# A change to a kernel

A Trainium2 kernel in raw Bass. Each change is traced through the code before it is run; then its result is given, and at the end why.

## The inputs

From the reference program:

~~~python
kernel_name = 'mk_flamingo_gated_d1_seqx_r8_a0ae12'
~~~

The reference program's inputs, by name, type and shape:

~~~text
x: float32 [16, 64, 256]
ctx_2048: float32 [16, 64, 256]
g_xattn: float32 [1]
g_ffn: float32 [1]
L0_xattn_Wq: float32 [64, 64]
L0_xattn_bq: float32 [64]
L0_xattn_Wk: float32 [64, 64]
L0_xattn_bk: float32 [64]
L0_xattn_Wv: float32 [64, 64]
L0_xattn_bv: float32 [64]
L0_xattn_Wo: float32 [64, 64]
L0_xattn_bo: float32 [64]
L0_ffn_w_gating: float32 [2, 256, 1024]
L0_ffn_w_linear: float32 [1024, 256]
~~~

## The kernel

This version passes the check below. Parts that the changes do not touch are left out, as marked.

~~~python
from contextlib import ExitStack
import numpy as np
import concourse.bass as bass
from concourse import mybir
ALU = mybir.AluOpType
ACT = mybir.ActivationFunctionType
AX = mybir.AxisListType
F32 = mybir.dt.float32
BF16 = mybir.dt.bfloat16
I32 = mybir.dt.int32
I16 = mybir.dt.int16
B, CH, T = 16, 64, 256
H, D = 8, 8
HID = 1024
P = 128
TILES = B // 2
UNITS = 2 * H
KC = T // P
EPS = 1e-5
SCORE_SCALE = 1.0 / float(np.sqrt(np.float32(D)))
Q_TERMS = (0, 0, 0, 1, 1, 2)
K_TERMS = (0, 1, 2, 0, 1, 0)
TERMS = len(Q_TERMS)
MAX_ROW = 64
F_CH = HID // P
PAIRS = F_CH // 2
ROWS = TILES * P
HALF = ROWS // 2
HEAD_ORDER = (0, 2, 4, 6, 1, 3, 5, 7)
E4M3_MAGIC = 1.5 * 2.0 ** 20
E4M3_MIN_NORMAL = 2.0 ** -6
F32_EXPONENT = 0x7F800000
BF16_EXPONENT = 0x7F80
BF16_ONES = 1.0 + 0x3F80 / 2.0 ** 23
def rope_tables():
    theta = (1.0 / np.float32(10000.0) ** (np.arange(0, D // 2, 2, dtype=np.float32) / np.float32(D // 2)))
    angle = np.arange(T, dtype=np.float32)[None, :] * theta.astype(np.float32)[:, None]
    cos, sin = np.ones((D, T), np.float32), np.zeros((D, T), np.float32)
    for d in range(D // 2):
        cos[d] = np.cos(angle[d % 2])
        sin[d] = np.sin(angle[d % 2]) * (-1.0 if d < 2 else 1.0)
    return np.tile(cos, (P // D, 1)), np.tile(sin, (P // D, 1))
def rope_partner():
    d = np.arange(CH) % D
    return np.arange(CH) - d + np.where(d < D // 2, (d + 2) % 4, d)
def flamingo_layer(nc, x, ctx, g_xattn, g_ffn, w_heads, b_heads, wo_bv, w_gating, w_linear, cos_sin, ident, out):
    x_tiles = x.rearrange("(s i) c t -> s c i t", s=2)
    ctx_tiles = ctx.rearrange("(s i) c t -> s c i t", s=2)
    out_tiles = out.rearrange("(s i) c t -> s c i t", s=2)
    parts_dram = nc.dram_tensor("parts_dram", (2, 2, P, TERMS, T), BF16, kind="Internal").ap()
    max_dram = nc.dram_tensor("max_dram", (2, 2, 2, UNITS, P), BF16, kind="Internal").ap()
    with ExitStack() as stack:
        def sb(name, shape, dt):
            return stack.enter_context(nc.sbuf_tensor(name, shape, dt))
        def sem(name):
            return stack.enter_context(nc.semaphore(name))
        x_sb = sb("x_sb", [P, TILES * T], F32)
        xn_sb = sb("xn_sb", [P, TILES * T], F32)
        ctx_sb = sb("ctx_sb", [P, TILES * T], F32)
        ctx_v = [sb(f"ctx_v{p}", [P, T], F32) for p in range(2)]
        w_proj = sb("w_proj", [P, 5 * P], F32)
        w_out = sb("w_out", [P, CH + 1], F32)
        w_o, bv_sb = w_out[:, 0:CH], w_out[:, CH:CH + 1]
        rope_sb = sb("rope_sb", [P, 2, T], F32)
        ident_f = sb("ident_f", [P, P], F32)
        ident_b = sb("ident_b", [P, P], BF16)
# ... lines 67 to 85 left out
        parts = sb("parts", [P, 3, 2 * T], BF16)
        q_exp = [sb(f"q_exp{p}", [P, UNITS * T], BF16) for p in range(2)]
        k_exp = [sb(f"k_exp{p}", [P, UNITS * T], BF16) for p in range(2)]
        v_ext = [sb(f"v_ext{p}", [P, KC * 2 * H, 32], F32) for p in range(2)]
        max_cols = sb("max_cols", [P, 2, UNITS], F32)
        max_parts = sb("max_parts", [P, 2, 2, UNITS], BF16)
        max_rows = sb("max_rows", [2 * UNITS, 2, P], BF16)
        probs = sb("probs", [P, 8, KC * T], F32)
        o_t = sb("o_t", [P, 2, T], F32)
# ... lines 95 to 108 left out
        gelu_b = sb("gelu_b", [P, 2, 2 * HALF], BF16)
        up_b = sb("up_b", [P, 2, 2 * HALF], BF16)
        act_b = sb("act_b", [P, 2, 2 * HALF], BF16)
        act_pow = sb("act_pow", [P, 2, 2 * HALF], BF16)
        act_sum = sb("act_sum", [P, 2, 2 * HALF], F32)
        act8 = sb("act8", [P, 2 * F_CH * HALF], BF16)
        ffn_b = sb("ffn_b", [P, TILES * T], BF16)
        def bank(name):
            return stack.enter_context(nc.psum_tensor(name, [P, 512], F32))
        exp_ps = [bank(f"exp_ps{n}") for n in range(2)]
        max_ps = [bank(f"max_ps{n}") for n in range(2)]
        pv_ps = [bank(f"pv_ps{n}") for n in range(2)]
        misc_a = bank("misc_a")
        misc_b = bank("misc_b")
        ffn_ps = (max_ps, exp_ps)
        turned_max = misc_a[0:2 * UNITS, 0:P // 2].bitcast(BF16)
        last_ps = (pv_ps[1], misc_b, exp_ps[0], exp_ps[1])
        def pair(buffer, slot):
            return buffer[:, slot]
        def turned_rows(bank):
            return bank[:].bitcast(BF16).rearrange("p (c r) -> p c r", c=KC)
        x0_loaded = sem("x0_loaded")
        x_loaded = sem("x_loaded")
        w_loaded = sem("w_loaded")
        consts_loaded = sem("consts_loaded")
        g_loaded = sem("g_loaded")
        wts_loaded = sem("wts_loaded")
        wts_pow = sem("wts_pow")
        wts_sum = sem("wts_sum")
        wts_ready = sem("wts_ready")
        zeroed_v = sem("zeroed_v")
        zeroed_p = sem("zeroed_p")
        gates_ready = sem("gates_ready")
        bias_done = sem("bias_done")
        ln1 = sem("ln1")
        xn_ready = sem("xn_ready")
        ctx0_loaded = sem("ctx0_loaded")
        ctx_loaded = sem("ctx_loaded")
        ctx_v_loaded = [sem(f"ctx_v_loaded{p}") for p in range(2)]
        proj_done = sem("proj_done")
        rope_done = sem("rope_done")
        v_done = sem("v_done")
        v_ready = sem("v_ready")
        cos_done = sem("cos_done")
        sin_done = sem("sin_done")
        qk_ready = sem("qk_ready")
        part0_ready = sem("part0_ready")
        left_ready = sem("left_ready")
        part1_ready = sem("part1_ready")
        part2_ready = sem("part2_ready")
        parts_stored = sem("parts_stored")
        expanded = [sem(f"expanded{s}") for s in range(2)]
        max_done = sem("max_done")
        reduced = sem("reduced")
        maxt_done = sem("maxt_done")
        maxpart_ready = sem("maxpart_ready")
        maxrow_ready = sem("maxrow_ready")
        max_stored = [sem(f"max_stored{s}") for s in range(2)]
        max_loaded = [sem(f"max_loaded{s}") for s in range(2)]
        scores_done = sem("scores_done")
        exp_done = sem("exp_done")
        pv_done = sem("pv_done")
        ot_ready = sem("ot_ready")
        inv_ready = sem("inv_ready")
        scaled = sem("scaled")
        onorm_ready = sem("onorm_ready")
        wo_done = sem("wo_done")
        y_ready = sem("y_ready")
        x1_ready = sem("x1_ready")
        ln2 = sem("ln2")
        xn2_ready = sem("xn2_ready")
        xn2_summed = sem("xn2_summed")
        xnb_ready = sem("xnb_ready")
# ... lines 182 to 191 left out
        W_DMAS = 5
        CONST_DMAS = 5
        PARTS_STORED = 6 * 16
        EXPANDED = 3 * 16
        NEWTON_STEPS = 3
        LN_STEPS = 6 + 4 * NEWTON_STEPS
        def wait(eng, s, count):
            if isinstance(count, int) and count <= 0:
                return
            eng.wait_ge(s, count)
        def cols(i, n):
            return bass.ds(i * n, n)
        def run_steps(eng, step):
            def one(k, known):
                step(k, known % 2, *(0 <= known + ahead < TILES for ahead in (3, 2, 1, 0, -1)))
            for k in range(-3, 1):
                one(k, k)
            with eng.Fori(1, TILES - 4, 2) as k:
                one(k, 1)
                one(k + 1, 2)
            for k in range(TILES - 3, TILES):
                one(k, k)
        def is_step(k, *steps):
            return isinstance(k, int) and k in steps
        def rsqrt_start(eng, s, count, moments, norm):
            value, half, y, _ = norm
            eng.tensor_scalar(value, moments, EPS, None, ALU.add).then_inc(s, 1)
            eng.tensor_scalar(half, moments, EPS, -0.5, ALU.add, ALU.mult).then_inc(s, 1)
            eng.wait_ge(s, count + 1)
            eng.tensor_scalar(y.bitcast(I32), value.bitcast(I32), 1, None, ALU.logical_shift_right).then_inc(s, 1)
            eng.wait_ge(s, count + 3)
            eng.tensor_scalar(y.bitcast(I32), y.bitcast(I32), -1.0, float(0x5F3759DF), ALU.mult, ALU.add).then_inc(s, 1)
        def rsqrt_newton(eng, s, count, norm):
            _, half, y, work = norm
            eng.wait_ge(s, count)
            if y.shape[1] == 1:
                eng.scalar_tensor_tensor(work, y, y, half, ALU.mult, ALU.mult).then_inc(s, 1)
                eng.wait_ge(s, count + 1)
            else:
                eng.tensor_tensor(work, y, y, ALU.mult).then_inc(s, 1)
                eng.wait_ge(s, count + 1)
# ... lines 233 to 238 left out
        def _(sp):
            def load_tiles(dst, src, first, last, loaded):
                for s in range(2):
                    sp.dma_start(dst[64 * s:64 * s + 64, first * T:last * T].rearrange("c (i t) -> c i t", t=T),
                                 src[s][:, first:last, :]).then_inc(loaded, 16)
            load_tiles(x_sb, x_tiles, 0, 1, x0_loaded)
            load_tiles(ctx_sb, ctx_tiles, 0, 1, ctx0_loaded)
            load_tiles(x_sb, x_tiles, 1, TILES, x_loaded)
            load_tiles(ctx_sb, ctx_tiles, 1, TILES, ctx_loaded)
            for n, g in enumerate((g_xattn, g_ffn)):
                sp.dma_start(gates[:, n:n + 1], g.broadcast_to((P, 1))).then_inc(g_loaded, 16)
# ... lines 250 to 253 left out
            def fetch_ctx(i, p):
                wait(sp, v_done, i - 1)
                for s in range(2):
                    src = ctx_tiles[s][:, bass.ds(i, 1), :].rearrange("c i t -> c (i t)")
                    sp.dma_start(ctx_v[p][64 * s:64 * s + 64, :], src).then_inc(ctx_v_loaded[p], 16)
            def max_trip(i, p, s):
                sp.wait_ge(maxrow_ready, 2 * i + s + 1)
                sp.dma_start(q_exp[p][MAX_ROW:MAX_ROW + 2, s * H * T:(s + 1) * H * T],
                             max_rows[:, s]).then_inc(max_loaded[s], 16)
            def send_out(i, p):
                part_sems = (part0_ready, part1_ready, part2_ready)
                for part, (first, count) in enumerate(((0, 3), (3, 2), (5, 1))):
                    sp.wait_ge(part_sems[part], i + 1)
                    src = parts[:, part:part + 1, 0:T].broadcast_to((P, count, T))
                    sp.dma_start(parts_dram[p, 0][:, first:first + count, :], src).then_inc(parts_stored, 16)
                for first, count in ((0, 3), (3, 2), (5, 1)):
                    sp.dma_start(parts_dram[p, 1][:, first:first + count, :],
                                 parts[:, 0:count, T:2 * T]).then_inc(parts_stored, 16)
            def bring_in(i, p, s):
                wait(sp, scores_done, UNITS * (i - 2) + H * (s + 1))
                if is_step(i, 1):
                    sp.wait_ge(max_done, H * s + 1)
                side = slice(s * H * T, (s + 1) * H * T)
                sp.dma_start(q_exp[p][MAX_ROW:MAX_ROW + 2, side], zero_rows[:]).then_inc(expanded[s], 16)
                sp.wait_ge(parts_stored, PARTS_STORED * (i + 1))
                for n, dst in enumerate((q_exp[p], k_exp[p])):
                    src = parts_dram[p, n][64 * s:64 * s + 64].rearrange("(u d) a t -> (d a) u t", d=D)
                    sp.dma_start(dst[0:TERMS * D, side].rearrange("r (u t) -> r u t", t=T),
                                 src).then_inc(expanded[s], 16)
            def step(k, par, project, split, maxima, exps, finish):
                if maxima:
                    bring_in(k + 1, 1 - par, 1)
                if exps:
                    max_trip(k, par, 1)
                if split:
# ... lines 289 to 291 left out
                    fetch_ctx(k + 2, par)
                    send_out(k + 2, par)
                    bring_in(k + 2, par, 0)
                if maxima:
                    max_trip(k + 1, 1 - par, 0)
            run_steps(sp, step)
            for i in range(TILES):
# ... lines 299 to 304 left out
        def _(pool):
# ... lines 306 to 311 left out
            def load_weights(n):
                wait(pool, wts_sum, n)
                if n < 2:
                    src = w_gating[n].rearrange("(c p) f -> p c f", p=P)
                    stage = w_stage[:].rearrange("p (c f) -> p c f", c=KC)
                else:
                    src = w_linear.rearrange("(f p) t -> p f t", p=P)
                    stage = w_stage[:].rearrange("p (f t) -> p f t", t=T)
                pool.dma_start(stage, src).then_inc(wts_loaded, 16)
            def add_weights(n):
                pool.wait_ge(wts_pow, 2 * n + 2)
                wait(pool, wts_ready, n)
                nc.gpsimd.tensor_tensor(w_sum[:], w_stage[:], w_pow[:], ALU.add).then_inc(wts_sum, 1)
            def round_weights(n):
                pool.wait_ge(wts_sum, n + 1)
                nc.gpsimd.tensor_tensor((w_gate8, w_up8, w_down8)[n][:], w_sum[:], w_pow[:],
                                        ALU.subtract).then_inc(wts_ready, 1)
            def split_parts(i):
                pool.wait_ge(qk_ready, i + 1)
                pool.wait_ge(part0_ready, i + 1)
                wait(pool, part2_ready, i)
                wait(pool, part1_ready, i)
                nc.gpsimd.tensor_tensor(left1[:], qk[:], parts[:, 0, :], ALU.subtract).then_inc(left_ready, 1)
                pool.wait_ge(left_ready, i + 1)
                pool.wait_ge(part1_ready, i + 1)
                nc.gpsimd.tensor_tensor(parts[:, 2, :], left1[:], parts[:, 1, :],
                                        ALU.subtract).then_inc(part2_ready, 1)
            def of_both(t):
                return t.rearrange("p (n t) -> p n t", n=2)
            table = [rope_sb[:, n:n + 1, :].broadcast_to((P, 2, T)) for n in range(2)]
            def rotate_by_cos(i):
                pool.wait_ge(rope_done, 4 * i + 2)
                wait(pool, qk_ready, i)
                nc.gpsimd.tensor_tensor(of_both(by_cos[:]), of_both(rope_a[:]), table[0],
                                        ALU.mult).then_inc(cos_done, 1)
            def rotate_by_sin(i):
                pool.wait_ge(rope_done, 4 * i + 4)
                nc.gpsimd.tensor_tensor(of_both(by_sin[:]), of_both(rope_b[:]), table[1],
                                        ALU.mult).then_inc(sin_done, 1)
                wait(pool, left_ready, i)
                wait(pool, part0_ready, i)
                pool.wait_ge(cos_done, i + 1)
                pool.wait_ge(sin_done, i + 1)
                nc.gpsimd.tensor_tensor(qk[:], by_cos[:], by_sin[:], ALU.add).then_inc(qk_ready, 1)
            norm2_ap = [n[:] for n in norm2]
            def second_newton(i):
                _, half, y, work = norm2_ap
                for n in range(NEWTON_STEPS):
                    base = LN_STEPS * i + 6 + 4 * n
                    pool.wait_ge(ln2, base)
                    nc.gpsimd.tensor_tensor(work, y, y, ALU.mult).then_inc(ln2, 1)
                    pool.wait_ge(ln2, base + 1)
                    nc.gpsimd.tensor_tensor(work, work, half, ALU.mult).then_inc(ln2, 1)
                    pool.wait_ge(ln2, base + 2)
                    nc.gpsimd.tensor_tensor(work, work, one_and_half[:], ALU.add).then_inc(ln2, 1)
                    pool.wait_ge(ln2, base + 3)
                    nc.gpsimd.tensor_tensor(y, work, y, ALU.mult).then_inc(ln2, 1)
            def residual(i):
                pool.wait_ge(y_ready, i + 1)
                nc.gpsimd.tensor_tensor(x_sb[:, cols(i, T)], x_sb[:, cols(i, T)], attn_y[:],
                                        ALU.add).then_inc(x1_ready, 1)
            def round_second(i):
                pool.wait_ge(xn2_ready, 3 * i + 3)
                wait(pool, xnb_ready, i)
                nc.gpsimd.tensor_tensor(xn2_sum[:], xn2[:], xn2_pow[:], ALU.add).then_inc(xn2_summed, 1)
                pool.wait_ge(xn2_summed, i + 1)
                nc.gpsimd.tensor_tensor(xn_b[:, cols(i, T)], xn2_sum[:], xn2_pow[:],
                                        ALU.subtract).then_inc(xnb_ready, 1)
            load_weights(0)
            pool.wait_ge(zeroed_p, 4)
            pool.wait_ge(w_loaded, 16 * W_DMAS)
            def step(k, par, project, split, maxima, exps, finish):
                if split:
                    split_parts(k + 2)
                if finish:
                    residual(k - 1)
                    if project:
                        rotate_by_cos(k + 3)
                    second_newton(k - 1)
                    if project:
                        rotate_by_sin(k + 3)
                    round_second(k - 1)
                elif project:
                    rotate_by_cos(k + 3)
                    rotate_by_sin(k + 3)
                for n, (add_in, round_in) in enumerate(((-2, -1), (TILES - 3, TILES - 3), (TILES - 1, TILES - 1))):
                    if is_step(k, add_in):
                        add_weights(n)
                        if n < 2:
                            load_weights(n + 1)
                    if is_step(k, round_in):
                        round_weights(n)
            run_steps(pool, step)
            residual(TILES - 1)
            def round_hidden(m, slot):
                pool.wait_ge(act_ready, 4 * m + 4)
                nc.gpsimd.tensor_tensor(act8[:, bass.ds(m * 2 * HALF, 2 * HALF)], pair(act_sum, slot),
                                        pair(act_pow, slot), ALU.subtract).then_inc(act8_ready, 1)
# ... lines 410 to 419 left out
        def _(act):
            act.wait_ge(zeroed_v, 1)
            w_blocks = w_proj[:].rearrange("c (n d) -> c n d", d=P)
            for s in range(2):
                act.dma_start(w_blocks[64 * s:64 * s + 64, :, 64 * s:64 * s + 64], w_heads).then_inc(w_loaded, 16)
            for s in range(2):
                act.dma_start(b_proj[64 * s:64 * s + 64, :], b_heads).then_inc(w_loaded, 16)
            act.dma_start(rope_sb[:], cos_sin).then_inc(w_loaded, 16)
            act.wait_ge(w_loaded, 16 * W_DMAS)
            def take_bias():
                act.wait_ge(g_loaded, 32)
                nc.scalar.activation(tanh_g[:], gates[:], ACT.Tanh).then_inc(gates_ready, 1)
                act.wait_ge(gates_ready, 1)
                act.wait_ge(bias_done, 1)
                nc.scalar.activation(out_bias[:], misc_b[:, 0:1], ACT.Identity, bias=b_proj[:, 4:5]).then_inc(
                    gates_ready, 1)
                act.wait_ge(gates_ready, 2)
                nc.scalar.activation(gated_bo[:], out_bias[:], ACT.Copy, scale=tanh_g[:, 0:1]).then_inc(
                    gates_ready, 1)
            def take_rope(i, direct):
                src, dst = (misc_b, rope_a) if direct else (misc_a, rope_b)
                act.wait_ge(proj_done, 2 * i + (1 if direct else 2))
                wait(act, cos_done if direct else sin_done, i)
                for n in range(2):
                    b = 2 * n + (0 if direct else 1)
                    nc.scalar.activation(dst[:, n * T:(n + 1) * T], src[:, n * T:(n + 1) * T], ACT.Identity,
                                         bias=b_proj[:, b:b + 1]).then_inc(rope_done, 1)
            def take_v(i, p):
                act.wait_ge(v_done, i + 1)
                wait(act, pv_done, 4 * (i - 1))
                dst = v_ext[p][:].rearrange("p (m b) r -> p m b r", b=2)
                src = misc_b[:, 0:2 * P].rearrange("p (m b d) -> p m b d", b=2, d=D)
                for hl in range(2):
                    nc.scalar.copy(dst[:, :, hl, hl * D:(hl + 1) * D], src[:, :, hl, :]).then_inc(v_ready, 1)
            def take_part0(i):
                act.wait_ge(qk_ready, i + 1)
                wait(act, parts_stored, PARTS_STORED * i)
                wait(act, part2_ready, i)
                nc.scalar.copy(parts[:, 0, :], qk[:]).then_inc(part0_ready, 1)
            def take_part1(i):
                act.wait_ge(left_ready, i + 1)
                nc.scalar.copy(parts[:, 1, :], left1[:]).then_inc(part1_ready, 1)
            def take_y(i):
                act.wait_ge(wo_done, i + 1)
                wait(act, x1_ready, i)
                if is_step(i, 0):
                    act.wait_ge(gates_ready, 3)
                nc.scalar.activation(attn_y[:], misc_a[:, 0:T], ACT.Identity, bias=gated_bo[:],
                                     scale=tanh_g[:, 0:1]).then_inc(y_ready, 1)
            def take_max(i, s):
                act.wait_ge(maxt_done, 2 * i + s + 1)
                wait(act, max_loaded[s], 16 * i)
                nc.scalar.copy(max_rows[:, s], turned_max).then_inc(maxrow_ready, 1)
            def take_turned(n, bank, first, count):
                act.wait_ge(xt_done, n + 1)
                at = slice(first % 4 * P, (first % 4 + count) * P)
                nc.scalar.copy(xn_t[:, first // 4, :, at], turned_rows(bank)[:, :, at]).then_inc(xt_ready, 1)
            def step(k, par, project, split, maxima, exps, finish):
                for u in range(UNITS):
                    if exps:
                        act.wait_ge(scores_done, UNITS * k + u + 1)
                        wait(act, pv_done, 4 * k + u // 4 - 1)
                        nc.scalar.activation(probs[:, u % 8, :], exp_ps[u % 2][:], ACT.Exp,
                                             scale=SCORE_SCALE).then_inc(exp_done, 1)
                    if u == 2 and exps:
                        take_max(k, 1)
                    if u == 1 and split:
                        take_part0(k + 2)
                    if u == 4 and split:
                        take_part1(k + 2)
                    if u == 5 and is_step(k, -2):
                        take_bias()
                    if u == 6 and maxima:
                        take_v(k + 1, 1 - par)
                    if u == 7 and finish:
                        take_y(k - 1)
                    if u == 9 and project:
                        take_rope(k + 3, True)
                    if u == 10 and maxima:
                        take_max(k + 1, 0)
                    if u == 13 and project:
                        take_rope(k + 3, False)
                    if u == 12 and is_step(k, TILES - 2):
                        take_turned(0, misc_b, 0, 4)
            run_steps(act, step)
            def gelu(j, slot, chunk):
                act.wait_ge(up_done, j + 1)
                at = slice(chunk * HALF, (chunk + 1) * HALF)
                nc.scalar.activation(gelu_b[:, slot, at], ffn_ps[chunk][0][:], ACT.Gelu_apprx_tanh).then_inc(
                    gelu_ready, 1)
                nc.scalar.copy(up_b[:, slot, at], ffn_ps[chunk][1][:]).then_inc(gelu_ready, 1)
            def take_down(i, bank):
                act.wait_ge(down_done, i + 1)
                nc.scalar.copy(ffn_b[:, cols(i, T)], bank[:, 0:T]).then_inc(ffnb_ready, 1)
            def gelu_pair(m, slot):
                wait(act, act_ready, 4 * (m - 2) + 1)
                for chunk in range(2):
                    gelu(2 * m + chunk, slot, chunk)
            for m in range(PAIRS):
# ... lines 519 to 521 left out
                if m == 1:
                    take_turned(1, misc_b, TILES // 2, TILES // 2 - 1)
            take_turned(2, misc_a, TILES - 1, 1)
            with act.Fori(PAIRS, 2 * PAIRS - 1, 2) as m:
                for slot in range(2):
# ... lines 527 to 531 left out
        def _(dve):
            nc.vector.memset(w_proj[:], 0.0).then_inc(zeroed_v, 1)
            nc.vector.memset(w_out[:], 0.0).then_inc(zeroed_v, 1)
            def first_norm(first, count, base):
# ... lines 536 to 543 left out
                rsqrt_start(dve, ln1, base + 2 * count, moments[:, first:first + count, 1], norm)
                steps = 2 if count == 1 else 3
                for n in range(NEWTON_STEPS):
                    rsqrt_newton(dve, ln1, base + 2 * count + 4 + steps * n, norm)
                base += 2 * count + 4 + steps * NEWTON_STEPS
                dve.wait_ge(ln1, base)
                for i in tiles:
                    nc.vector.tensor_scalar(xn_sb[:, i * T:(i + 1) * T], x_sb[:, i * T:(i + 1) * T],
                                            moments[:, i, 0:1], norm1[2][:, i:i + 1], ALU.subtract,
                                            ALU.mult).then_inc(xn_ready, 1)
                return base
            dve.wait_ge(x0_loaded, 32)
# ... lines 556 to 571 left out
            def max_high(i, s):
                dve.wait_ge(reduced, UNITS * i + H * (s + 1))
                wait(dve, maxt_done, 2 * (i - 1) + s + 1)
                nc.vector.tensor_scalar(max_parts[:, s, 0, :], max_cols[:, s, :], -1.0, None,
                                        ALU.mult).then_inc(maxpart_ready, 1)
            def max_low(i, s):
                dve.wait_ge(maxpart_ready, 4 * i + 2 * s + 1)
                nc.vector.scalar_tensor_tensor(max_parts[:, s, 1, :], max_cols[:, s, :], -1.0, max_parts[:, s, 0, :],
                                               ALU.mult, ALU.subtract).then_inc(maxpart_ready, 1)
            blocks = o_t[:].rearrange("p s t -> p (s t)").rearrange("p (n r) -> p n r", r=32)
# ... lines 582 to 598 left out
            def second_stats(i):
                dve.wait_ge(x1_ready, i + 1)
                nc.vector.bn_stats(stats2[:], x_sb[:, cols(i, T)]).then_inc(ln2, 1)
            def second_moments(i):
                dve.wait_ge(ln2, LN_STEPS * i + 1)
                nc.vector.memset(norm2[3][:], 0.0)
                nc.vector.bn_aggr(moments2[:], stats2[:]).then_inc(ln2, 1)
            def second_guess(i):
                dve.wait_ge(ln2, LN_STEPS * i + 2)
                rsqrt_start(dve, ln2, LN_STEPS * i + 2, moments2[:, 1:2], [n[:] for n in norm2])
            def second_apply(i):
                dve.wait_ge(ln2, LN_STEPS * (i + 1))
                wait(dve, xnb_ready, i)
                nc.vector.tensor_scalar(xn2[:], x_sb[:, cols(i, T)], moments2[:, 0:1], norm2[2][:], ALU.subtract,
                                        ALU.mult).then_inc(xn2_ready, 1)
            def second_powers(i, part):
                dve.wait_ge(xn2_ready, 3 * i + 1 + part)
                if part == 0:
                    nc.vector.tensor_scalar(xn2_pow[:].bitcast(I32), xn2[:].bitcast(I32), F32_EXPONENT, None,
                                            ALU.bitwise_and).then_inc(xn2_ready, 1)
                else:
                    nc.vector.tensor_scalar(xn2_pow[:], xn2_pow[:], E4M3_MAGIC, E4M3_MAGIC * E4M3_MIN_NORMAL,
                                            ALU.mult, ALU.max).then_inc(xn2_ready, 1)
            def weight_powers(n):
                dve.wait_ge(wts_loaded, 16 * (n + 1))
                wait(dve, wts_ready, n)
                nc.vector.tensor_scalar(w_pow[:].bitcast(I32), w_stage[:].bitcast(I32), F32_EXPONENT, None,
                                        ALU.bitwise_and).then_inc(wts_pow, 1)
                dve.wait_ge(wts_pow, 2 * n + 1)
                nc.vector.tensor_scalar(w_pow[:], w_pow[:], E4M3_MAGIC, E4M3_MAGIC * E4M3_MIN_NORMAL, ALU.mult,
                                        ALU.max).then_inc(wts_pow, 1)
            def step(k, par, project, split, maxima, exps, finish):
                for u in range(UNITS):
                    if maxima:
                        i = k + 1
                        s, h = u // H, u % H
                        dve.wait_ge(max_done, UNITS * i + u + 1)
                        if h == 0:
                            wait(dve, maxpart_ready, 4 * (i - 1) + 2 * s + 2)
                        nc.vector.tensor_reduce(max_cols[:, s, 2 * h:2 * h + 2],
                                                max_ps[u % 2][:].rearrange("p (c t) -> p c t", c=KC),
                                                AX.X, ALU.max).then_inc(reduced, 1)
                    if u == 0 and exps:
                        max_low(k, 1)
                    if u in (2, 3, 4, 5) and finish:
                        divide(k - 1, 1 - par, u - 2)
                    if u == 8 and maxima:
                        max_high(k + 1, 0)
                    if u == 9 and maxima:
                        max_low(k + 1, 0)
                    if u == 9 and finish:
                        second_stats(k - 1)
                    if u == 10 and finish:
                        second_moments(k - 1)
                    if u == 11 and finish:
                        second_guess(k - 1)
                    if u == 14 and finish:
                        second_apply(k - 1)
                    if u == 15 and finish:
                        second_powers(k - 1, 0)
                    if u == 15 and maxima:
                        max_high(k + 1, 1)
                    if u == 15 and finish:
                        second_powers(k - 1, 1)
                    if u == 4 and is_step(k, TILES - 1):
                        weight_powers(2)
                if is_step(k, -3, 0):
                    weight_powers(k // 3 + 1)
            run_steps(dve, step)
# ... lines 668 to 682 left out
            def output(i):
                dve.wait_ge(ffnb_ready, i + 1)
                nc.vector.scalar_tensor_tensor(x_sb[:, cols(i, T)], ffn_b[:, cols(i, T)], tanh_g[:, 1:2],
                                               x_sb[:, cols(i, T)], ALU.mult, ALU.add).then_inc(out_ready, 1)
            for m in range(PAIRS):
                hidden(m, m % 2)
# ... lines 689 to 697 left out
                for slot in range(2):
                    hidden(m + slot, slot)
                    output(m + slot - PAIRS)
            for n in range(TILES // 2):
                output(TILES // 2 + n)
        @block.tensor
        def _(pe):
            pe.wait_ge(w_loaded, 16 * W_DMAS)
            def project_bias():
                pe.wait_ge(consts_loaded, 16 * CONST_DMAS)
                pe.wait_ge(zeroed_v, 11)
                pe.wait_ge(rope_done, 4)
                for s in range(2):
                    mm = nc.tensor.matmul(misc_b[64 * s:64 * s + 64, 0:1], w_o, bv_sb, start=True, stop=True)
                mm.then_inc(bias_done, 1)
            def project_half(i, direct):
                dst = misc_b if direct else misc_a
                n = 0 if direct else 1
                pe.wait_ge(xn_ready, i + 1)
                pe.wait_ge(ctx0_loaded if is_step(i, 0) else ctx_loaded, 32)
                nc.tensor.matmul(dst[:, 0:T], w_proj[:, n * P:(n + 1) * P], xn_sb[:, cols(i, T)], start=True, stop=True)
                nc.tensor.matmul(dst[:, T:2 * T], w_proj[:, (2 + n) * P:(3 + n) * P],
                                 ctx_sb[:, cols(i, T)], start=True, stop=True).then_inc(proj_done, 1)
            def project_v(i, p):
                pe.wait_ge(ctx_v_loaded[p], 16 * (i - p) + 32)
                for c in range(KC):
                    mm = nc.tensor.matmul(misc_b[:, c * P:(c + 1) * P], ctx_v[p][:, c * P:(c + 1) * P],
                                          w_proj[:, 4 * P:5 * P],
                                          start=True, stop=True)
                mm.then_inc(v_done, 1)
            def maximum_scores(i, p, u):
                wait(pe, reduced, UNITS * i + u - 1)
                for c in range(KC):
                    mm = nc.tensor.matmul(max_ps[u % 2][:, c * T:(c + 1) * T],
                                          q_exp[p][:, u * T + c * P:u * T + (c + 1) * P],
                                          k_exp[p][:, u * T:(u + 1) * T], start=True, stop=True)
                mm.then_inc(max_done, 1)
            def scores(i, p, u):
                wait(pe, exp_done, UNITS * i + u - 1)
                at = (u // H * H + HEAD_ORDER[u % H]) * T
                for c in range(KC):
                    mm = nc.tensor.matmul(exp_ps[u % 2][:, c * T:(c + 1) * T], k_exp[p][:, at + c * P:at + (c + 1) * P],
                                          q_exp[p][:, at:at + T], start=True, stop=True)
                mm.then_inc(scores_done, 1)
            def weigh(i, p, n):
                s, hl = n // 2, n % 2
                pe.wait_ge(exp_done, UNITS * i + 4 * n + 4)
                if n == 0:
                    pe.wait_ge(v_ready, 2 * (i + 1))
                    wait(pe, ot_ready, i - 1)
                for c in range(KC):
                    for g in range(4):
                        mm = nc.tensor.matmul(pv_ps[p][32 * g:32 * g + 32, s * T:(s + 1) * T],
                                              v_ext[p][:, (c * 2 + s) * H + 2 * g + hl, :],
                                              probs[:, (4 * n + g) % 8, c * T:(c + 1) * T],
                                              start=(hl == 0 and c == 0), stop=(hl == 1 and c == KC - 1))
                mm.then_inc(pv_done, 1)
            def turn_maxima(i, s):
                pe.wait_ge(maxpart_ready, 4 * i + 2 * s + 2)
                nc.tensor.transpose(turned_max, max_parts[:, s].rearrange("p j u -> p (j u)"),
                                    ident_b[:]).then_inc(maxt_done, 1)
            def out_projection(i):
                pe.wait_ge(onorm_ready, i + 1)
                for s in range(2):
                    mm = nc.tensor.matmul(misc_a[64 * s:64 * s + 64, 0:T], w_o, o_norm[:, s, :], start=True,
                                          stop=True)
                mm.then_inc(wo_done, 1)
            def turn_rows(bank, first, count):
                pe.wait_ge(xnb_ready, first + count)
                for c in range(KC):
                    for i in range(first, first + count):
                        mm = nc.tensor.transpose(turned_rows(bank)[:, c, i % 4 * P:(i % 4 + 1) * P],
                                                 xn_b[:, i * T + c * P:i * T + (c + 1) * P], ident_b[:])
                mm.then_inc(xt_done, 1)
            def step(k, par, project, split, maxima, exps, finish):
                def capped(i, by):
                    return by * (min(i, TILES - 1) + 1) if isinstance(i, int) else by * (i + 1)
                if is_step(k, -2):
                    project_bias()
                for u in range(UNITS):
                    if maxima:
                        if u % H == 0:
                            pe.wait_ge(expanded[u // H], EXPANDED * (k + 2))
                        maximum_scores(k + 1, 1 - par, u)
                    if exps:
                        if u % H == 0:
                            pe.wait_ge(max_loaded[u // H], 16 * (k + 1))
                        scores(k, par, u)
                    if u == 1 and finish:
                        weigh(k - 1, 1 - par, 3)
                    if u == 2 and exps:
                        wait(pe, rope_done, capped(k + 2, 4))
                        wait(pe, maxrow_ready, 2 * k + 1)
                        wait(pe, y_ready, k - 1)
                        turn_maxima(k, 1)
                    if u == 3 and maxima:
                        wait(pe, rope_done, capped(k + 2, 4))
                        project_v(k + 1, 1 - par)
                    if u == 7 and finish:
                        wait(pe, maxrow_ready, capped(k, 2))
                        out_projection(k - 1)
                    if u == 8 and project:
                        if is_step(k, -2):
                            pe.wait_ge(gates_ready, 2)
                        wait(pe, v_ready, 2 * (k + 2))
                        project_half(k + 3, True)
                    if u == 10 and maxima:
                        wait(pe, y_ready, k)
                        wait(pe, maxrow_ready, 2 * (k + 1))
                        turn_maxima(k + 1, 0)
                    if u == 12 and project:
                        wait(pe, rope_done, 4 * (k + 3))
                        wait(pe, maxrow_ready, 2 * (k + 1) + 1)
                        project_half(k + 3, False)
                    if u == 10 and is_step(k, TILES - 2):
                        pe.wait_ge(v_ready, 2 * TILES)
                        turn_rows(misc_b, 0, 4)
                    if u in (5, 9, 13) and exps:
                        weigh(k, par, (u - 5) // 4)
            run_steps(pe, step)
            def gate_and_up(j, f, half, slot):
                wait(pe, gelu_ready, 2 * (j - 1))
                for w, dst in zip((w_gate8, w_up8), ffn_ps[slot]):
                    for c in range(KC):
                        mm = nc.tensor.matmul(dst[:], w[:, bass.ds(f * P + c * HID, P)], xn_t[:, half, c, :],
                                              start=(c == 0), stop=(c == KC - 1))
                mm.then_inc(up_done, 1)
            def down(at, bank):
                for f in range(F_CH):
                    mm = nc.tensor.matmul(bank[:, 0:T], act8[:, bass.ds(at + f * HALF, P)],
                                          w_down8[:, f * T:(f + 1) * T], start=(f == 0), stop=(f == F_CH - 1))
                mm.then_inc(down_done, 1)
# ... lines 830 to 832 left out
            for f in range(F_CH):
                gate_and_up(f, f, 0, f % 2)
                if f == 1:
                    pe.wait_ge(maxrow_ready, 2 * TILES)
                    out_projection(TILES - 1)
                if f == 3:
                    turn_rows(misc_b, TILES // 2, TILES // 2 - 1)
            pe.wait_ge(y_ready, TILES)
            turn_rows(misc_a, TILES - 1, 1)
            pe.wait_ge(xt_ready, 3)
            def second_half(m, first):
                for n in range(2):
                    gate_and_up(2 * m + n, 2 * (m - PAIRS) + n, 1, n)
                if first:
                    pe.wait_ge(wts_ready, 3)
                    pe.wait_ge(act8_ready, PAIRS)
                else:
                    pe.wait_ge(ffnb_ready, m - PAIRS)
                down((m - PAIRS) * P, pv_ps[0])
            second_half(PAIRS, True)
            with pe.Fori(PAIRS + 1, 2 * PAIRS, 1) as m:
                second_half(m, False)
            pe.wait_ge(act8_ready, 2 * PAIRS)
            for n in range(TILES // 2):
                down(F_CH * HALF + n * P, last_ps[n])
def kernel(x, ctx_2048, g_xattn, g_ffn, L0_xattn_Wq, L0_xattn_bq, L0_xattn_Wk, L0_xattn_bk, L0_xattn_Wv, L0_xattn_bv,
# ... lines 859 to 863 left out
    def column(b):
        return np.asarray(b).reshape(CH, 1)
    def turned(w):
        return np.asarray(w).T
# ... lines 868 to 876 left out
    }
    nc = bacc.Bacc("TRN2", target_bir_lowering=False, num_devices=1)
    arrays = {f"in_{name}": np.ascontiguousarray(a) for name, a in ins.items()}
    args = [nc.dram_tensor(name, a.shape, mybir.dt.from_np(a.dtype), kind="ExternalInput").ap()
            for name, a in arrays.items()]
    out = nc.dram_tensor("out", (B, CH, T), F32, kind="ExternalOutput").ap()
# ... lines 883 to 885 left out
~~~

## The check

Each version is built for the chip and then run in the instruction-level simulator with its race detector on. The run must end, and the outputs must be finite and agree with the reference within bounds. A version can fail by a data race, a semaphore race, a deadlock, NaN or inf, wrong values, a read of memory that it has not written, or a refusal by the build. The simulator fills memory that was never written with NaN and refuses most reads of bytes that still belong to an earlier tile.

## Change 1, to the kernel above

~~~diff
--- before.py
+++ after.py
@@ -23,6 +23,7 @@
 TERMS = len(Q_TERMS)
 MAX_ROW = 64
 F_CH = HID // P
+DIRECT_AT, OUT_AT, TURN_AT, ROTATED_AT, V_AT = 3, 7, 10, 11, 14
 PAIRS = F_CH // 2
 ROWS = TILES * P
 HALF = ROWS // 2
@@ -48,7 +49,6 @@
     ctx_tiles = ctx.rearrange("(s i) c t -> s c i t", s=2)
     out_tiles = out.rearrange("(s i) c t -> s c i t", s=2)
     parts_dram = nc.dram_tensor("parts_dram", (2, 2, P, TERMS, T), BF16, kind="Internal").ap()
-    max_dram = nc.dram_tensor("max_dram", (2, 2, 2, UNITS, P), BF16, kind="Internal").ap()
     with ExitStack() as stack:
         def sb(name, shape, dt):
             return stack.enter_context(nc.sbuf_tensor(name, shape, dt))
@@ -121,7 +121,7 @@
         misc_a = bank("misc_a")
         misc_b = bank("misc_b")
         ffn_ps = (max_ps, exp_ps)
-        turned_max = misc_a[0:2 * UNITS, 0:P // 2].bitcast(BF16)
+        turned_max = [bank[0:2 * UNITS, 0:P // 2].bitcast(BF16) for bank in (misc_b, misc_a)]
         last_ps = (pv_ps[1], misc_b, exp_ps[0], exp_ps[1])
         def pair(buffer, slot):
             return buffer[:, slot]
@@ -163,7 +163,6 @@
         maxt_done = sem("maxt_done")
         maxpart_ready = sem("maxpart_ready")
         maxrow_ready = sem("maxrow_ready")
-        max_stored = [sem(f"max_stored{s}") for s in range(2)]
         max_loaded = [sem(f"max_loaded{s}") for s in range(2)]
         scores_done = sem("scores_done")
         exp_done = sem("exp_done")
@@ -384,9 +383,9 @@
                 if split:
                     split_parts(k + 2)
                 if finish:
-                    residual(k - 1)
                     if project:
                         rotate_by_cos(k + 3)
+                    residual(k - 1)
                     second_newton(k - 1)
                     if project:
                         rotate_by_sin(k + 3)
@@ -438,7 +437,7 @@
                     gates_ready, 1)
             def take_rope(i, direct):
                 src, dst = (misc_b, rope_a) if direct else (misc_a, rope_b)
-                act.wait_ge(proj_done, 2 * i + (1 if direct else 2))
+                act.wait_ge(proj_done, 4 * i + (2 if direct else 4))
                 wait(act, cos_done if direct else sin_done, i)
                 for n in range(2):
                     b = 2 * n + (0 if direct else 1)
@@ -469,7 +468,7 @@
             def take_max(i, s):
                 act.wait_ge(maxt_done, 2 * i + s + 1)
                 wait(act, max_loaded[s], 16 * i)
-                nc.scalar.copy(max_rows[:, s], turned_max).then_inc(maxrow_ready, 1)
+                nc.scalar.copy(max_rows[:, s], turned_max[s]).then_inc(maxrow_ready, 1)
             def take_turned(n, bank, first, count):
                 act.wait_ge(xt_done, n + 1)
                 at = slice(first % 4 * P, (first % 4 + count) * P)
@@ -481,6 +480,8 @@
                         wait(act, pv_done, 4 * k + u // 4 - 1)
                         nc.scalar.activation(probs[:, u % 8, :], exp_ps[u % 2][:], ACT.Exp,
                                              scale=SCORE_SCALE).then_inc(exp_done, 1)
+                    if u == 0 and exps:
+                        take_v(k, par)
                     if u == 2 and exps:
                         take_max(k, 1)
                     if u == 1 and split:
@@ -489,17 +490,15 @@
                         take_part1(k + 2)
                     if u == 5 and is_step(k, -2):
                         take_bias()
-                    if u == 6 and maxima:
-                        take_v(k + 1, 1 - par)
                     if u == 7 and finish:
                         take_y(k - 1)
-                    if u == 9 and project:
-                        take_rope(k + 3, True)
                     if u == 10 and maxima:
                         take_max(k + 1, 0)
-                    if u == 13 and project:
+                    if u == DIRECT_AT + 2 and project:
+                        take_rope(k + 3, True)
+                    if u == ROTATED_AT + 2 and project:
                         take_rope(k + 3, False)
-                    if u == 12 and is_step(k, TILES - 2):
+                    if u == 4 and is_step(k, TILES - 1):
                         take_turned(0, misc_b, 0, 4)
             run_steps(act, step)
             def gelu(j, slot, chunk):
@@ -710,14 +709,16 @@
                 for s in range(2):
                     mm = nc.tensor.matmul(misc_b[64 * s:64 * s + 64, 0:1], w_o, bv_sb, start=True, stop=True)
                 mm.then_inc(bias_done, 1)
-            def project_half(i, direct):
-                dst = misc_b if direct else misc_a
-                n = 0 if direct else 1
-                pe.wait_ge(xn_ready, i + 1)
-                pe.wait_ge(ctx0_loaded if is_step(i, 0) else ctx_loaded, 32)
-                nc.tensor.matmul(dst[:, 0:T], w_proj[:, n * P:(n + 1) * P], xn_sb[:, cols(i, T)], start=True, stop=True)
-                nc.tensor.matmul(dst[:, T:2 * T], w_proj[:, (2 + n) * P:(3 + n) * P],
-                                 ctx_sb[:, cols(i, T)], start=True, stop=True).then_inc(proj_done, 1)
+            def project_part(i, direct, of_k):
+                dst, n = (misc_b, 0) if direct else (misc_a, 1)
+                if of_k:
+                    pe.wait_ge(ctx0_loaded if is_step(i, 0) else ctx_loaded, 32)
+                    nc.tensor.matmul(dst[:, T:2 * T], w_proj[:, (2 + n) * P:(3 + n) * P], ctx_sb[:, cols(i, T)],
+                                     start=True, stop=True).then_inc(proj_done, 1)
+                else:
+                    pe.wait_ge(xn_ready, i + 1)
+                    nc.tensor.matmul(dst[:, 0:T], w_proj[:, n * P:(n + 1) * P], xn_sb[:, cols(i, T)], start=True,
+                                     stop=True).then_inc(proj_done, 1)
             def project_v(i, p):
                 pe.wait_ge(ctx_v_loaded[p], 16 * (i - p) + 32)
                 for c in range(KC):
@@ -754,7 +755,7 @@
                 mm.then_inc(pv_done, 1)
             def turn_maxima(i, s):
                 pe.wait_ge(maxpart_ready, 4 * i + 2 * s + 2)
-                nc.tensor.transpose(turned_max, max_parts[:, s].rearrange("p j u -> p (j u)"),
+                nc.tensor.transpose(turned_max[s], max_parts[:, s].rearrange("p j u -> p (j u)"),
                                     ident_b[:]).then_inc(maxt_done, 1)
             def out_projection(i):
                 pe.wait_ge(onorm_ready, i + 1)
@@ -787,29 +788,35 @@
                         weigh(k - 1, 1 - par, 3)
                     if u == 2 and exps:
                         wait(pe, rope_done, capped(k + 2, 4))
-                        wait(pe, maxrow_ready, 2 * k + 1)
                         wait(pe, y_ready, k - 1)
                         turn_maxima(k, 1)
-                    if u == 3 and maxima:
-                        wait(pe, rope_done, capped(k + 2, 4))
-                        project_v(k + 1, 1 - par)
-                    if u == 7 and finish:
+                    if u == DIRECT_AT and project:
+                        if is_step(k, -2):
+                            pe.wait_ge(gates_ready, 2)
+                        wait(pe, rope_done, 4 * (k + 3))
+                        wait(pe, v_ready, 2 * (k + 1))
+                        project_part(k + 3, True, False)
+                    if u == DIRECT_AT + 1 and project:
+                        project_part(k + 3, True, True)
+                    if u == OUT_AT and finish:
                         wait(pe, maxrow_ready, capped(k, 2))
                         out_projection(k - 1)
-                    if u == 8 and project:
-                        if is_step(k, -2):
-                            pe.wait_ge(gates_ready, 2)
-                        wait(pe, v_ready, 2 * (k + 2))
-                        project_half(k + 3, True)
-                    if u == 10 and maxima:
+                    if u == TURN_AT and maxima:
+                        if project:
+                            pe.wait_ge(rope_done, 4 * (k + 3) + 2)
+                        wait(pe, v_ready, 2 * (k + 1))
+                        turn_maxima(k + 1, 0)
+                    if u == ROTATED_AT and project:
+                        wait(pe, rope_done, 4 * (k + 3))
+                        wait(pe, maxrow_ready, 2 * (k + 1))
                         wait(pe, y_ready, k)
-                        wait(pe, maxrow_ready, 2 * (k + 1))
-                        turn_maxima(k + 1, 0)
-                    if u == 12 and project:
-                        wait(pe, rope_done, 4 * (k + 3))
+                        project_part(k + 3, False, False)
+                    if u == ROTATED_AT + 1 and project:
+                        project_part(k + 3, False, True)
+                    if u == V_AT and maxima:
                         wait(pe, maxrow_ready, 2 * (k + 1) + 1)
-                        project_half(k + 3, False)
-                    if u == 10 and is_step(k, TILES - 2):
+                        project_v(k + 1, 1 - par)
+                    if u == 3 and is_step(k, TILES - 1):
                         pe.wait_ge(v_ready, 2 * TILES)
                         turn_rows(misc_b, 0, 4)
                     if u in (5, 9, 13) and exps:
~~~

### Trace

**Step 1. The hunks, in order.**
- Constants `DIRECT_AT, OUT_AT, TURN_AT, ROTATED_AT, V_AT = 3, 7, 10, 11, 14` give unit positions.
- `max_dram` and `max_stored` are deleted.
- `turned_max` becomes a list: s=0 in `misc_b`, s=1 in `misc_a`.
- Pool: `rotate_by_cos(k + 3)` goes before `residual(k - 1)`.
- Act: `take_rope` counts become 4i+2 and 4i+4; `take_max` indexes the list; `take_v(k, par)` moves to u=0 of the next step; the direct rope read moves to u=5 and the rotated one stays at u=13; `take_turned(0, ...)` moves to step 7, u=4.
- PE: `project_half` splits into `project_part`, each part adding 1 to `proj_done`. The direct parts go to u=3, 4, the rotated ones to u=11, 12, `project_v` to u=14 and the first `turn_rows` to step 7, u=3. Waits on `rope_done`, `maxrow_ready`, `y_ready` and `v_ready` are redistributed.

**Step 2. Deleted and new names.** The printed `max_trip` sends `max_rows[:, s]` straight to `q_exp`, and nothing printed uses `max_dram` or `max_stored`. The SP lines left out (250-253, 289-291, 299-304) cannot be inspected. `for bank in (misc_b, misc_a)` sits in a comprehension, so the function `bank` is not rebound. Both uses of `turned_max` carry `[s]`; `project_half` has no remaining printed caller.

**Step 3. The loop.** TILES = 8. Steps run k = -3..0, then 1..4 in the Fori, then 5, 6, 7. `project` holds for k = -3..4, `maxima` for -1..6, `exps` for 0..7, `finish` for 1..7.

**Step 4. `proj_done`.** For tile i PE adds in the order direct Q, direct K, rotated Q, rotated K. After direct K the count is 4i+2, after rotated K 4i+4; tile 0 gives 2 and 4, tile 7 gives 30 and 32. These equal `4 * i + (2 if direct else 4)`. Only PE increments, and the PSUM page of the Trainium skill says matmuls start and complete in program order, so each count names one event.

**Step 5. `misc_b`, one cycle.** Can the direct projection overwrite something unread?
- At u=3 of step k the earlier contents are `project_v(k)` from step k-1. `wait(pe, v_ready, 2 * (k + 1))` is met after both copies of `take_v(k)`. For k=0 it is 2, for k=4 it is 10; for k=-3..-1 it is nonpositive and no V was projected.
- At k=-2 the contents are the bias column; `pe.wait_ge(gates_ready, 2)` follows the activation that reads `misc_b[:, 0:1]`. `project_bias` itself waits for `rope_done` 4, so tile 0 is already read.
- At k=-1 the contents are direct tile 1, covered by `rope_done` 4(k+3)=8.
- At u=10 the transpose overwrites the direct projection: `pe.wait_ge(rope_done, 4 * (k + 3) + 2)` is 10 at k=-1 and 30 at k=4, the count after the two direct reads. At k=5, 6 there is no new projection, and `v_ready` 12 and 14 cover V.
- At u=14 `project_v(k + 1)` waits `maxrow_ready` 2(k+1)+1. Act's order of maxima is (0,0), (0,1), (1,0), so (k+1,0) is number 2(k+1)+1: 1 at k=-1, 15 at k=6. The transposed rows have been copied out.

The reads on this bank are all ordered before the next write, which also settles bank collisions on it.

**Step 6. `misc_a`.** The wait `maxrow_ready, 2 * k + 1` at u=2 is removed; it protected the s=0 maxima, which no longer live here.
- u=2, `turn_maxima(k, 1)`: the last contents at k=0..5 are rotated tile k+2, read when `rope_done` reaches 4(k+3). Steps 6 and 7 hold `out_projection(k-2)`, read when `y_ready` is k-1: 5 and 6.
- u=7, `out_projection(k - 1)`: `capped(k, 2)` gives 2(k+1), after `take_max(k, 1)`.
- u=11: the contents are `out_projection(k-1)`, and `y_ready, k` covers `take_y(k-1)`. At k=0 they are the (0,1) maxima, and `maxrow_ready` 2 covers them. At k=-2 and -1 `rope_done` 4(k+3) covers the earlier rotated tile.
- The tail `out_projection(7)` follows `out_projection(6)`. PE's u=13 `weigh(7, ., 2)` waits for `exp_done` 124, which Act adds after `take_y(6)` in its FIFO, so that read is past.

**Step 7. V path.** Does delaying V by a step starve or overwrite anything? `take_v(k)` writes `v_ext[k%2]`, last read by `weigh(k-2)`, whose final group makes `pv_done` 4(k-1); that is the count waited for. It is issued at u=1 of step k-1. `weigh(k, ., 0)` at u=5 waits `v_ready` 2(k+1), supplied at Act's u=0. `fetch_ctx(k+2)` waits `v_done` k+1, which is `project_v(k)`, issued at u=14 of step k-1. `project_v(k+1)` needs the fetch SP issued in step k-1. Each wait points backwards.

**Step 8. Deadlock at the start.** At k=-2, PE's u=3 needs `gates_ready` 2. Act reaches `take_bias` at u=5, listed before `take_rope(1, True)` of the same unit, after `take_part0(0)` and `take_part1(0)`, which depend only on step -3's `qk` and on Pool's `split_parts(0)`. `bias_done` was issued at the top of PE's step. At k=0, PE's u=3 waits for Act's u=0, which needs `scores_done` 1 and `v_done` 1, both issued earlier by PE.

**Step 9. Deadlock in a middle trip, k=2.** Pool now waits in `rotate_by_cos(5)` for `rope_done` 22 before `residual(1)`. That comes from Act's u=5, after PE's u=4; Act's wait is `cos_done` 5, from Pool's step 1. `residual(1)` needs `y_ready` 2 at Act's u=7, after PE's u=7 and DVE's divides at u=2..5 (body left out). DVE's u=9 waits on that residual, then u=11 feeds `second_newton`; PE's u=10 transpose needs DVE's `max_low` at u=9, placed before `second_stats`. `rotate_by_sin(5)` needs Act's u=13, after PE's u=12, which needs only Act's u=2 and u=7. `round_second` waits on DVE's u=15, which needs PE's u=15; PE's u=14 needs Act's u=10. Nothing returns to a later item.

**Step 10. Pool reorder data.** `by_cos` is guarded by `qk_ready` i and `rope_a` by `cos_done`; `residual` touches `x_sb` and `attn_y` only. No operand is shared, so the swap is harmless.

**Step 11. First `turn_rows`.** At step 7, u=3, PE waits `v_ready` 16 and `xnb_ready` 4. `take_v(7)` is at Act's u=0 of step 7 and tiles 0 to 3 were rounded by step 4. `misc_b` last held V of tile 7. Act copies it out at u=4, ahead of every `gelu`. The PE wait for `xt_ready` before the tail would lie in lines left out; the counter's order is unchanged.

**Step 12. Operand legality and has_written.** The `misc_b` transpose writes 32 partitions by 128 bf16 from column 0, an even contiguous run as the PSUM page requires of 2-byte transposes, and Act reads just that. It clears bits in the bank, but every matmul on either misc bank is a single one with `start=True`, so no partial sum is lost.

**Step 13. Weighing.** No fault was found. The riskiest new access is the s=0 transpose into `misc_b` between the direct projection and V; `pe.wait_ge(rope_done, 4 * (k + 3) + 2)` closes it in front, `wait(pe, maxrow_ready, 2 * (k + 1) + 1)` behind. Remaining doubt lies in the unseen lines. The version is expected to pass.

Verdict before the run: it passes the check (chance of passing: 90 in 100).

### Result

The version passed the check.

## Why change 1 passed

A near version failed with a data race:

~~~text
PsumBankConflict: PSUM bank conflict (core 0): PE WRITE(misc_b) and the earlier Activation READ(misc_b) both use PSUM bank 7, partitions 0-31, and nothing orders them: the earlier instruction is Activation instruction #16 and engine PE is only synchronized with Activation instructions through #13.
Prior Instruction I-817 : ACT Activation out=[dt.float32@rope_a_set+256:[[512, 128], [1, 256]]] in=[dt.float32@misc_b_set+256:[[512, 128], [1, 256]], dt.float32@b_proj_set+2:[[5, 128], [1, 1]], 1, 0] func=ActivationFunctionType.Identity  update:S[rope_done]++1
[cut]
~~~

From that version to this one:

~~~diff
--- before.py
+++ after.py
@@ -794,4 +794,5 @@
                         if is_step(k, -2):
                             pe.wait_ge(gates_ready, 2)
+                        wait(pe, rope_done, 4 * (k + 3))
                         wait(pe, v_ready, 2 * (k + 1))
                         project_part(k + 3, True, False)
~~~

The riskiest place is `misc_b` at PE's u == `DIRECT_AT` in step k=-1, where `project_part(2, True, False)` overwrites the direct projection of tile 1. The guard is `wait(pe, rope_done, 4 * (k + 3))`, here 8, which counts both direct reads of tile 1.

Without it only `wait(pe, v_ready, 2 * (k + 1))` stands there, and its count at k=-1 is 0, so `wait` returns without an instruction. From k=0 that V wait is enough, because Act runs in order and `take_v(k)` follows the reads of step k-1. At k=-2 `project_bias` has already waited for `rope_done` 4.

The message fits. It names Act's read of `misc_b_set+256` into `rope_a_set+256` as instruction #16. Counting five DMAs, four copies for tile 0, two parts and three bias activations makes #13 the second `gates_ready` and #16 the second direct read of tile 1. PE was synchronized only through #13, which is its `gates_ready` 2 wait. The PE write is likely the direct tile-2 matmul, since its instruction is cut.

The rule comes from the message and the PSUM page of the Trainium skill: two engines must not touch one bank and quadrant at once. The other seams of `misc_b` and `misc_a` have printed waits.

On a chip. No chip run of this version is shown, and a pass in the simulator leaves that open.

The trace in hindsight. Step 5 decided it: "At k=-1 the contents are direct tile 1, covered by `rope_done` 4(k+3)=8" is exactly the wait the near version lacks.

Step 12 is false: "every matmul on either misc bank is a single one with `start=True`". `last_ps` contains `misc_b`, and `down` chains F_CH = 8 matmuls there with `start=(f == 0)`. No transpose falls inside that chain.

Step 9 is false: PE's u=12 "needs only Act's u=2 and u=7". PE's `scores` at u=12 also waits for `exp_done` 43, from Act's u=10; no cycle results.

Steps 2, 9 and 11 left points to lines not printed; the pass settles them for the simulator only.

To carry over. When readers and writers of a shared PSUM bank are moved between pipeline steps, evaluate each guarding wait in the prologue trips too: a wait whose count is zero there orders nothing, so another must cover the bank's previous reader.
